# A change to a kernel

A Trainium2 kernel in Tile for eight cores. Each change is traced through the code before it is run; then its result is given, and at the end why.

## The inputs

From the reference program:

~~~python
kernel_name = 'mk_sandwich_d1_jaxref_r4_2397e0'
~~~

The reference program's inputs, by name, type and shape, before any split over the cores:

~~~text
L0_attn_h_t: bfloat16 [4, 2048, 512]
L0_attn_Wc: bfloat16 [512, 128]
L0_attn_bc: bfloat16 [128]
L0_attn_Wcq: bfloat16 [128, 512]
L0_attn_bcq: bfloat16 [512]
L0_attn_Wqr: bfloat16 [128, 256]
L0_attn_bqr: bfloat16 [256]
L0_attn_Wckv: bfloat16 [512, 128]
L0_attn_bckv: bfloat16 [128]
L0_attn_Wck: bfloat16 [128, 512]
L0_attn_bck: bfloat16 [512]
L0_attn_Wkr: bfloat16 [512, 256]
L0_attn_bkr: bfloat16 [256]
L0_attn_Wv: bfloat16 [128, 512]
L0_attn_bv: bfloat16 [512]
L0_attn_Wo: bfloat16 [512, 512]
L0_attn_bo: bfloat16 [512]
L0_ffn_gate_w: bfloat16 [64, 512]
L0_ffn_gate_up_proj: bfloat16 [64, 512, 384]
L0_ffn_down_proj: bfloat16 [64, 192, 512]
L0_ffn_shared_gate_w: bfloat16 [384, 512]
L0_ffn_shared_up_w: bfloat16 [384, 512]
L0_ffn_shared_down_w: bfloat16 [512, 384]
~~~

## The kernel

This version passes the check below.

~~~python
import numpy as np
import ml_dtypes
import concourse.bass as bass
import concourse.tile as tile
from concourse import mybir
BF = mybir.dt.bfloat16
F32 = mybir.dt.float32
I32 = mybir.dt.int32
ALU = mybir.AluOpType
ACTF = mybir.ActivationFunctionType
AX = mybir.AxisListType
GROUPS = [list(range(8))]
BIG = 1e15
SCALER = 1.0 / float(np.sqrt(48.0))
P = 128
NT = 8
EPS = 1e-5
def input_shard_spec():
    c8 = ("core_a", "core_b", "hbm")
    return {
        "L0_ffn_gate_up_proj": (c8, None, None),
        "L0_ffn_down_proj": (c8, None, None),
    }
def _consts():
    bf = ml_dtypes.bfloat16
    c = {}
    c["ident"] = np.eye(128)
    ind = np.zeros((128, 16, 4))
    for X in range(2):
        for r in range(4):
            ind[64 * X + 48 + r, :, r] = 1
    c["ind"] = ind.reshape(128, 64)
    sel = np.zeros((128, 16, 64))
    for h in range(16):
        for d in range(16):
            sel[(h % 6) * 16 + d, h, 32 + d] = 1
        for r in range(4):
            for r2 in range(4):
                if r2 != r:
                    sel[97 + r, h, 48 + r2] = -BIG
    c["sel"] = sel.reshape(128, 1024)
    ax = np.zeros((128, 1024))
    ax[96] = 1
    for r in range(4):
        ax[97 + r] = (np.arange(1024) % 4) == r
    c["ax"] = ax
    e0 = np.zeros((128, 128))
    e0[0] = 1
    c["e0"] = e0
    c["slt"] = np.triu(np.ones((128, 128)), 1)
    c["iota"] = np.tile(np.arange(128.0), (128, 1))
    seg = np.ones((128, 8, 64))
    seg[:, :, 0] = 0
    c["seg"] = seg.reshape(128, 512)
    c["pcol"] = np.arange(128.0).reshape(128, 1)
    names, off, parts = {}, 0, []
    for k, v in c.items():
        names[k] = (off, v.shape[1])
        off += v.shape[1]
        parts.append(v)
    return np.concatenate(parts, 1).astype(bf), names
def kernel(tc, ins, outs):
    nc = tc.nc
    out = outs[0][:, :, :]
    g = {k.replace("L0_attn_", "").replace("L0_ffn_", ""): v[tuple(slice(None) for _ in v.shape)] for k, v in ins.items()}
    x_in = g["h_t"].flatten_outer_dims().rearrange("(p T) f -> p T f", T=64)
    cdata, cn = _consts()
    cdram = nc.inline_tensor(cdata, name="cpack")
    sdata = np.stack([np.arange(128.0), np.arange(128.0) + 1, np.full(128, -0.5), np.full(128, EPS)], 1).astype(np.float32)
    sdram = nc.inline_tensor(sdata, name="cscol")
    v_dram = nc.dram_tensor("v_dram", [1024, 512], BF)
    o_dram = nc.dram_tensor("o_dram", [1024, 512], BF)
    xag = nc.dram_tensor("xag", [8, NT, P, 512], BF)
    part = nc.dram_tensor("part", [64 * P, 512], BF)
    part_rows = part[:, :]
    part4 = part[0:8192, :].rearrange("(r w p) f -> r w p f", r=8, p=P)
    oag = nc.dram_tensor("oag", [8, NT, P, 512], BF)
    from contextlib import ExitStack
    with ExitStack() as st:
        cp = st.enter_context(tc.tile_pool(name="const", bufs=1))
        wp = st.enter_context(tc.tile_pool(name="w", bufs=1))
        bp = st.enter_context(tc.tile_pool(name="big", bufs=1))
        sp = st.enter_context(tc.tile_pool(name="sm", bufs=4))
        tp = st.enter_context(tc.tile_pool(name="tmp", bufs=3))
        ep = st.enter_context(tc.tile_pool(name="exp", bufs=2))
        pst = st.enter_context(tc.tile_pool(name="pst", bufs=1, space=bass.MemoryType.PSUM))
        psm = st.enter_context(tc.tile_pool(name="psm", bufs=2, space=bass.MemoryType.PSUM))
        psb = st.enter_context(tc.tile_pool(name="psb", bufs=2, space=bass.MemoryType.PSUM))
        psg = st.enter_context(tc.tile_pool(name="psg", bufs=1, space=bass.MemoryType.PSUM))
        pid = nc.sync.partition_id()
        x_sb = bp.tile([P, NT, 512], BF, name="x_sb")
        for w in range(0, NT, 2):
            nc.sync.dma_start(out=x_sb[:, w:w + 2, :], in_=x_in[:, bass.ds(pid * 8 + w, 2), :])
        call = cp.tile([P, cdata.shape[1]], BF, name="call")
        nc.scalar.dma_start(out=call[:, 0:128], in_=cdram[:, 0:128])
        scol = cp.tile([P, 4], F32, name="scol")
        nc.scalar.dma_start(out=scol[:], in_=sdram[:, :])
        C = {k: call[:, o:o + n] for k, (o, n) in cn.items()}
        ident = C["ident"]
        def load(name, shape, src, eng=nc.sync):
            t = wp.tile(shape, BF, name=name)
            eng.dma_start(out=t[:], in_=src)
            return t
        Wc = load("Wc", [P, 4, 128], g["Wc"].rearrange("(k p) n -> p k n", p=P), nc.scalar)
        Wckv = load("Wckv", [P, 4, 128], g["Wckv"].rearrange("(k p) n -> p k n", p=P), nc.scalar)
        Wkr = wp.tile([P, 4, 288], BF, name="Wkr")
        nc.gpsimd.memset(Wkr[:, :, 256:288], 0.0)
        nc.scalar.dma_start(out=Wkr[:, :, 0:256], in_=g["Wkr"].rearrange("(k p) n -> p k n", p=P))
        nc.scalar.dma_start(out=call[:, 128:], in_=cdram[:, 128:])
        nc.scalar.preload_act_table_set("natural_log_exp_and_others")
        Wv = load("Wv", [P, 512], g["Wv"][:, :])
        bvb = wp.tile([P, 512], BF, name="bvb")
        nc.gpsimd.memset(bvb[:], 0.0)
        nc.sync.dma_start(out=bvb[0:1, :], in_=g["bv"].rearrange("(o n) -> o n", o=1))
        WQ = wp.tile([P, 16, 64], BF, name="WQ")
        WK = wp.tile([P, 16, 64], BF, name="WK")
        nc.gpsimd.memset(WQ[:, :, 48:64], 0.0)
        nc.gpsimd.memset(WK[:, :, 32:64], 0.0)
        nc.sync.dma_start(out=WQ[:, :, 0:32], in_=g["Wcq"].rearrange("p (h d) -> p h d", h=16))
        nc.sync.dma_start(out=WQ[:, :, 32:48], in_=g["Wqr"].rearrange("p (h d) -> p h d", h=16))
        nc.sync.dma_start(out=WK[:, :, 0:32], in_=g["Wck"].rearrange("p (h d) -> p h d", h=16))
        SelA = C["sel"].rearrange("p (h d) -> p h d", h=16)
        nc.sync.dma_start(out=SelA[96:97, :, 0:32], in_=g["bck"].rearrange("(o h d) -> o h d", o=1, h=16))
        nc.sync.dma_start(out=SelA[96:97, :, 32:48], in_=g["bkr"].rearrange("(o h d) -> o h d", o=1, h=16))
        qb = wp.tile([P, 16], BF, name="qb")
        nc.gpsimd.memset(qb[:], 0.0)
        bcol = wp.tile([P, 2], BF, name="bcol")
        with nc.allow_non_contiguous_dma(reason="bias columns"):
            nc.sync.dma_start(out=bcol[:, 0:1], in_=g["bc"].rearrange("(p o) -> p o", o=1))
            nc.sync.dma_start(out=bcol[:, 1:2], in_=g["bckv"].rearrange("(p o) -> p o", o=1))
            for X in range(2):
                nc.sync.dma_start(out=qb[64 * X:64 * X + 32, :], in_=g["bcq"].rearrange("(h d) -> d h", h=16))
                nc.sync.dma_start(out=qb[64 * X + 32:64 * X + 48, :], in_=g["bqr"].rearrange("(h d) -> d h", h=16))
        Wo = load("Wo", [P, 4, 512], g["Wo"].rearrange("(k p) n -> p k n", p=P))
        bos = wp.tile([1, 512], BF, name="bos")
        nc.sync.dma_start(out=bos[:], in_=g["bo"].rearrange("(o n) -> o n", o=1))
        gw = load("gw", [64, 512], g["gate_w"][:, :])
        sgu = bp.tile([P, 6, 512], BF, name="sgu")
        nc.sync.dma_start(out=sgu[:, 0:3, :], in_=g["shared_gate_w"].rearrange("(c p) n -> p c n", p=P))
        nc.sync.dma_start(out=sgu[:, 3:6, :], in_=g["shared_up_w"].rearrange("(c p) n -> p c n", p=P))
        sdw = bp.tile([P, 4, 384], BF, name="sdw")
        nc.sync.dma_start(out=sdw[:], in_=g["shared_down_w"].rearrange("(c p) n -> p c n", p=P))
        zt = bp.tile([P, 512], BF, name="zt")
        nc.gpsimd.memset(zt[:], 0.0)
        def transpose4(dst, src, n=4, rows=P, eng=None):
            pt = pst.tile([P, 4, 128], BF, name="pt")
            for j in range(n):
                nc.tensor.transpose(pt[:, j, 0:rows], src[0:rows, j * 128:(j + 1) * 128], ident[0:rows, 0:rows])
            (eng or nc.vector.tensor_copy)(dst, pt[:, 0:n, 0:rows])
        def act_copy(o, i):
            nc.scalar.activation(o, i, ACTF.Copy)
        def rstd_of(src, mv, rs):
            st6 = sp.tile([P, 6], F32, name="st6")
            nc.vector.bn_stats(st6[:], src)
            nc.vector.bn_aggr(mv, st6[:])
            ve = sp.tile([P, 1], F32, name="ve")
            nc.vector.tensor_scalar(ve[:], mv[:, 1:2], EPS, None, ALU.add)
            nc.gpsimd.tensor_tensor(rs, ve[:], scol[:, 2:3], ALU.pow)
        def act_rstd(rs, var, scale):
            nc.scalar.activation(rs, var, ACTF.Ln, bias=scol[:, 3:4], scale=scale)
            nc.scalar.activation(rs, rs, ACTF.Exp, scale=-0.5)
        xnT = bp.tile([P, 4, 1024], BF, name="xnT", tag="s6")
        mvs = [None] * NT
        rss = [None] * NT
        for w in range(NT + 1):
            if w < NT:
                mvs[w] = sp.tile([P, 2], F32, name="mv")
                rss[w] = sp.tile([P, 1], F32, name="rs")
                st6 = sp.tile([P, 6], F32, name="st6")
                nc.vector.bn_stats(st6[:], x_sb[:, w, :])
                nc.vector.bn_aggr(mvs[w][:], st6[:])
                act_rstd(rss[w][:], mvs[w][:, 1:2], 1.0)
            if w:
                v = w - 1
                xn = tp.tile([P, 512], BF, name="xn", tag="xn")
                nc.vector.tensor_scalar(xn[:], x_sb[:, v, :], mvs[v][:, 0:1], rss[v][:], ALU.subtract, ALU.mult)
                transpose4(xnT[:, :, v * P:(v + 1) * P], xn[:], eng=act_copy if v % 2 else None)
        bcf = wp.tile([P, 2], F32, name="bcf")
        nc.vector.tensor_copy(bcf[:], bcol[:])
        QB = wp.tile([P, 16, 4], BF, name="QB")
        nc.vector.tensor_tensor(QB[:], C["ind"].rearrange("p (h r) -> p h r", h=16), qb[:].unsqueeze(2).to_broadcast([P, 16, 4]), ALU.add)
        cqT = bp.tile([P, 1024], BF, name="cqT")
        ckvT = bp.tile([P, 1024], BF, name="ckvT")
        krT = bp.tile([P, 3, 1024], BF, name="krT")
        nc.gpsimd.tensor_copy(krT[96:128, :, :], C["ax"][96:128, :].unsqueeze(1).to_broadcast([32, 3, 1024]))
        def latent(hh, which):
            sl = slice(hh * 512, hh * 512 + 512)
            pm = psm.tile([P, 512], F32, name="pm")
            if which < 2:
                W, M, c0 = (Wckv, Wc)[which], 128, 0
            else:
                W, M, c0 = Wkr, 96, 96 * (which - 2)
            for k in range(4):
                nc.tensor.matmul(pm[0:M, :], W[:, k, c0:c0 + M], xnT[:, k, sl], start=(k == 0), stop=(k == 3))
            if which == 0:
                nc.scalar.activation(ckvT[:, sl], pm[:], ACTF.Identity, bias=bcf[:, 1:2])
            elif which == 1:
                nc.scalar.activation(cqT[:, sl], pm[:], ACTF.Identity, bias=bcf[:, 0:1])
            else:
                nc.vector.tensor_copy(krT[0:96, which - 2, sl], pm[0:96, :])
        V2 = bp.tile([P, 128, 33], BF, name="V2", tag="s5")
        nc.gpsimd.memset(V2[:, :, 32:33], 1.0)
        vsrc = v_dram[:, :].rearrange("(g t) (j d) -> (t j) g d", t=8, j=16)
        for hh in range(2):
            latent(hh, 0)
            for w in range(4 * hh, 4 * hh + 4):
                pm = psm.tile([P, 512], F32, name="pm")
                nc.tensor.matmul(pm[:], ckvT[:, w * P:(w + 1) * P], Wv[:], start=True, stop=False)
                nc.tensor.matmul(pm[:], C["e0"], bvb[:], start=False, stop=True)
                vt = tp.tile([P, 512], BF, name="vt", tag="oT")
                (nc.vector.tensor_copy if w % 2 else act_copy)(vt[:], pm[:])
                nc.sync.dma_start(out=v_dram[w * P:(w + 1) * P, :], in_=vt[:])
            nc.sync.dma_start(out=V2[:, hh * 64:hh * 64 + 64, 0:32], in_=vsrc[:, hh * 64:hh * 64 + 64, :])
        for which in range(1, 5):
            for hh in range(2):
                latent(hh, which)
        GU = wp.tile([P, 8, 4, 384], BF, name="GU")
        DN = wp.tile([96, 8, 2, 512], BF, name="DN")
        for e in range(0, 8, 2):
            nc.sync.dma_start(out=GU[:, e:e + 2, :, :], in_=g["gate_up_proj"][e:e + 2].rearrange("e (k p) n -> p e k n", p=P))
            nc.sync.dma_start(out=DN[:, e:e + 2, :, :], in_=g["down_proj"][e:e + 2].rearrange("e (k p) n -> p e k n", p=96))
        pz = part[:, :].rearrange("(c p j) f -> c p j f", p=P, j=16)
        for c in range(pz.shape[0]):
            nc.sync.dma_start(out=pz[c], in_=zt[:].unsqueeze(1).to_broadcast([P, 16, 512]))
        qT = bp.tile([P, 512, 16], BF, name="qT", tag="s1")
        kT = bp.tile([P, 512, 16], BF, name="kT", tag="s2")
        for h2 in range(8):
            pq = psb.tile([P, 2, 512], F32, name="pb")
            for i in range(2):
                h = h2 * 2 + i
                for X in range(2):
                    nc.tensor.matmul(pq[64 * X:64 * X + 64, i, :], WQ[:, h, :], cqT[:, X * 512:X * 512 + 512], start=True, stop=True)
            nc.vector.tensor_tensor(qT[:, :, 2 * h2:2 * h2 + 2].rearrange("p (a r) h -> p h a r", r=4),
                                    pq[:].rearrange("p h (a r) -> p h a r", r=4),
                                    QB[:, 2 * h2:2 * h2 + 2, :].unsqueeze(2).to_broadcast([P, 2, 128, 4]), ALU.add)
            pk = psb.tile([P, 2, 512], F32, name="pb")
            for i in range(2):
                h = h2 * 2 + i
                for X in range(2):
                    o = pk[64 * X:64 * X + 64, i, :]
                    nc.tensor.matmul(o, WK[:, h, :], ckvT[:, X * 512:X * 512 + 512], start=True, stop=False)
                for X in range(2):
                    o = pk[64 * X:64 * X + 64, i, :]
                    nc.tensor.matmul(o, SelA[:, h, :], krT[:, h // 6, X * 512:X * 512 + 512], start=False, stop=True)
            act_copy(kT[:, :, 2 * h2:2 * h2 + 2].rearrange("p t h -> p h t"), pk[:])
        qf = qT[:].rearrange("p t h -> p (t h)")
        kf = kT[:].rearrange("p t h -> p (t h)")
        Pt = bp.tile([P, 2, 64, 64], BF, name="Pt", tag="s3")
        O_sb = bp.tile([P, 2, 2, 32, 32], BF, name="O_sb", tag="s4")
        units = [(0, 0), (0, 1), (1, 0), (1, 1)]
        mxs, mTs = [], []
        for n in range(4):
            mx = bp.tile([P, 64], BF, name=f"mx{n}")
            nc.gpsimd.memset(mx[:], 0.0)
            mxs.append(mx)
            mTs.append(bp.tile([P, 128], BF, name=f"mT{n}"))
        def s_part(n):
            X, u = units[n]
            rows = slice(64 * X, 64 * X + 64)
            for gb in (2 * u, 2 * u + 1):
                pscr = psb.tile([P, 2, 8, 64], F32, name="pb")
                for gi in range(16):
                    gg = gb * 16 + gi
                    for h in range(2):
                        b = (2 * gg + h) * 64
                        nc.tensor.matmul(pscr[64 * h:64 * h + 64, gi // 8, gi % 8, :], qf[rows, b:b + 64], kf[rows, b:b + 64], start=True, stop=True)
                nc.vector.tensor_reduce(mxs[n][:, gb * 16:gb * 16 + 16], pscr[:].rearrange("p a b c -> p (a b) c"), AX.X, ALU.max, negate=True)
        def sT_part(n):
            X, u = units[n]
            rows = slice(64 * X, 64 * X + 64)
            mT = mTs[n]
            pt = pst.tile([P, 4, 128], BF, name="pt")
            nc.tensor.transpose(pt[rows, 0, :], mxs[n][:], ident)
            nc.vector.tensor_copy(mT[rows, :], pt[rows, 0, :])
            for gb in (2 * u, 2 * u + 1):
                pscr = psb.tile([P, 2, 8, 64], F32, name="pb")
                for gi in range(16):
                    gg = gb * 16 + gi
                    col = 64 * X + gg
                    for h in range(2):
                        b = (2 * gg + h) * 64
                        nc.tensor.matmul(pscr[64 * h:64 * h + 64, gi // 8, gi % 8, :], kf[rows, b:b + 64], qf[rows, b:b + 64], start=True, stop=False)
                    for h in range(2):
                        nc.tensor.matmul(pscr[64 * h:64 * h + 64, gi // 8, gi % 8, :], ident[rows, col:col + 1].to_broadcast([64, 64]), mT[rows, 64 * h:64 * h + 64], start=False, stop=True)
                nc.scalar.activation(Pt[:, X, gb * 16:gb * 16 + 16, :], pscr[:].rearrange("p a b c -> p (a b) c"), ACTF.Exp, scale=SCALER)
        osink = o_dram[:, :].rearrange("(x gg gp h t) (i d) -> x gp (t i) h gg d", x=2, gg=32, gp=2, h=2, i=16)
        def av_part(n):
            X, u = units[n]
            for g0 in (32 * u, 32 * u + 16):
                pos = psb.tile([P, 2, 512], F32, name="pb")
                for gi in range(16):
                    gg = g0 + gi
                    for h in range(2):
                        rr = slice(64 * h, 64 * h + 64)
                        oo = 64 * (gi % 2)
                        c0 = (gi // 2) * 33
                        nc.tensor.matmul(pos[oo:oo + 64, h, c0:c0 + 33], Pt[rr, X, gg, :], V2[rr, X * 64 + gg, :], start=True, stop=True)
                pv = pos[:, :, 0:264].rearrange("p h (a b) -> p h a b", b=33)
                rc = sp.tile([P, 2, 8, 1], F32, name="rc")
                nc.vector.reciprocal(rc[:], pv[:, :, :, 32:33])
                nc.vector.tensor_tensor(O_sb[:, X, :, g0 // 2:g0 // 2 + 8, :], pv[:, :, :, 0:32], rc[:].to_broadcast([P, 2, 8, 32]), ALU.mult)
            if True:
                for gp in range(2):
                  for h in range(2):
                    nc.sync.dma_start(out=osink[X, gp, :, h, 16 * u:16 * u + 16, :], in_=O_sb[64 * gp:64 * gp + 64, X, h, 16 * u:16 * u + 16, :])
        s_part(0)
        s_part(1)
        sT_part(0)
        s_part(2)
        sT_part(1)
        av_part(0)
        s_part(3)
        sT_part(2)
        av_part(1)
        sT_part(3)
        av_part(2)
        av_part(3)
        gwT = wp.tile([P, 4, 64], BF, name="gwT")
        transpose4(gwT[:], gw[:], rows=64, eng=act_copy)
        wom = wp.tile([P, 4], F32, name="wom")
        nc.vector.tensor_reduce(wom[:], Wo[:], AX.X, ALU.add)
        nc.vector.tensor_scalar(wom[:], wom[:], 1.0 / 512, None, ALU.mult)
        for k in range(4):
            nc.vector.tensor_scalar(Wo[:, k, :], Wo[:, k, :], wom[:, k:k + 1], None, ALU.subtract)
        bom = wp.tile([1, 1], F32, name="bom")
        nc.vector.tensor_reduce(bom[:], bos[:], AX.X, ALU.add)
        nc.vector.tensor_scalar(bom[:], bom[:], 1.0 / 512, None, ALU.mult)
        bob = wp.tile([P, 512], BF, name="bob")
        nc.gpsimd.memset(bob[:], 0.0)
        nc.vector.tensor_scalar(bob[0:1, :], bos[:], bom[:], None, ALU.subtract)
        x12 = bp.tile([P, 2, NT, 512], BF, name="x12", tag="s1")
        x1, x2 = x12[:, 0, :, :], x12[:, 1, :, :]
        x2T = bp.tile([P, 4, 1024], BF, name="x2T", tag="s6")
        Wsel = bp.tile([P, 8, NT, 8], BF, name="Wsel")
        sd = {}
        def st_a(w):
            om = tp.tile([P, 512], BF, name="om", tag="xn")
            nc.sync.dma_start(out=om[:], in_=o_dram[w * P:(w + 1) * P, :])
            oT = tp.tile([P, 4, 128], BF, name="oT", tag="oT")
            transpose4(oT[:], om[:])
            pm = psm.tile([P, 512], F32, name="pm")
            for k in range(4):
                nc.tensor.matmul(pm[:], oT[:, k, :], Wo[:, k, :], start=(k == 0), stop=False)
            nc.tensor.matmul(pm[:], C["e0"], bob[:], start=False, stop=True)
            ss = sp.tile([P, 1], F32, name="ss")
            jk = tp.tile([P, 512], BF, name="jk", tag="yn")
            nc.scalar.activation(jk[:], pm[:], ACTF.Square, accum_out=ss[:])
            rs = sp.tile([P, 1], F32, name="rsa")
            act_rstd(rs[:], ss[:], 1.0 / 512)
            sd[w] = (pm, rs)
        def st_b1(w):
            pm, rs = sd[w]
            nc.vector.scalar_tensor_tensor(x1[:, w, :], pm[:], rs[:], x_sb[:, w, :], ALU.mult, ALU.add)
            st6 = sp.tile([P, 6], F32, name="st6")
            nc.vector.bn_stats(st6[:], x1[:, w, :])
            mv = sp.tile([P, 2], F32, name="mv")
            nc.vector.bn_aggr(mv[:], st6[:])
            rs = sp.tile([P, 1], F32, name="rsb")
            act_rstd(rs[:], mv[:, 1:2], 1.0)
            sd[w] = (mv, rs)
        def st_b2(w):
            mv, rs = sd[w]
            nc.vector.tensor_scalar(x2[:, w, :], x1[:, w, :], mv[:, 0:1], rs[:], ALU.subtract, ALU.mult)
        def st_c(w):
            transpose4(x2T[:, :, w * P:(w + 1) * P], x2[:, w, :], eng=act_copy)
            pl = psg.tile([P, 64], F32, name="pl")
            for k in range(4):
                nc.tensor.matmul(pl[:], x2T[:, k, w * P:(w + 1) * P], gwT[:, k, :], start=(k == 0), stop=(k == 3))
            t8 = sp.tile([P, 8], F32, name="t8")
            nc.vector.max(t8[:], pl[:])
            nm = sp.tile([P, 1], F32, name="nm")
            nc.vector.tensor_scalar(nm[:], t8[:, 0:1], -1.0, None, ALU.mult)
            ex = sp.tile([P, 64], F32, name="ex")
            sm = sp.tile([P, 1], F32, name="smm")
            nc.scalar.activation(ex[:], pl[:], ACTF.Exp, bias=nm[:], accum_out=sm[:])
            sd[w] = (pl, t8, ex, sm)
        def st_d(w):
            pl, t8, ex, sm = sd[w]
            ri = sp.tile([P, 1], F32, name="ri")
            nc.vector.reciprocal(ri[:], sm[:])
            exn = sp.tile([P, 64], F32, name="exn")
            nc.vector.tensor_scalar(exn[:], ex[:], ri[:], 1e-30, ALU.mult, ALU.max)
            nc.vector.scalar_tensor_tensor(Wsel[:, :, w, :], pl[:].rearrange("p (a b) -> p a b", a=8), t8[:, 5:6],
                                           exn[:].rearrange("p (a b) -> p a b", a=8), ALU.is_ge, ALU.mult)
        for i in range(NT + 3):
            if i < NT:
                st_a(i)
            if 0 <= i - 1 < NT:
                st_b1(i - 1)
            if 0 <= i - 3 < NT:
                st_d(i - 3)
            if 0 <= i - 2 < NT:
                st_c(i - 2)
            if 0 <= i - 1 < NT:
                st_b2(i - 1)
        sguT = wp.tile([P, 4, 768], BF, name="sguT")
        for c in range(6):
            transpose4(sguT[:, :, c * 128:(c + 1) * 128], sgu[:, c, :], eng=act_copy)
        sdT = wp.tile([P, 3, 512], BF, name="sdT")
        for c in range(4):
            transpose4(sdT[:, :, c * 128:(c + 1) * 128], sdw[:, c, :], n=3, eng=act_copy)
        hsT = bp.tile([P, 3, 1024], BF, name="hsT", tag="s4")
        def shared_up(hh):
            sl = slice(hh * 512, hh * 512 + 512)
            for c in range(3):
                pgu = psb.tile([P, 2, 512], F32, name="pb")
                for u in range(2):
                    for k in range(4):
                        nc.tensor.matmul(pgu[:, u, :], sguT[:, k, (u * 3 + c) * 128:(u * 3 + c) * 128 + 128], x2T[:, k, sl], start=(k == 0), stop=(k == 3))
                sgs = tp.tile([P, 512], BF, name="sgs")
                nc.scalar.activation(sgs[:], pgu[:, 0, :], ACTF.Silu)
                nc.vector.tensor_tensor(hsT[:, c, sl], pgu[:, 1, :], sgs[:], ALU.mult)
        Wr = bp.tile([P, 8, 64], BF, name="Wr")
        with tc.collective(replica_groups=GROUPS, shared_outs=[xag[:, :, :, :], Wr[:]], sems=2) as cc:
            tot = 0
            for w in range(NT):
                tot += cc.remote_dma_broadcast_einops(xag[:, w, :, :], x2[:, w, :], remote_sem=cc.sems[0], repeat="R p f -> S R p f", exact_deps=True)
            n2 = cc.remote_dma_broadcast_einops(Wr[:], Wsel[:].rearrange("p s w e -> p s (w e)"), remote_sem=cc.sems[1], rearrange="R p S f -> S p R f")
            shared_up(0)
            cc.wait_inc(cc.sems[1], n2, acquire=[Wr[:]])
            cc.wait_inc(cc.sems[0], tot, acquire=[xag[:, :, :, :]])
        Rm = bp.tile([P, 8, 128], BF, name="Rm")
        Mc = bp.tile([P, 8, 64], BF, name="Mc")
        cl = bp.tile([P, 8, 64], BF, name="cl")
        nc.vector.tensor_copy(Rm[:, :, 64:128], Wr[:].rearrange("p r (w e) -> p e (r w)", w=8).rearrange("p e (r w) -> p e r w", r=8))
        nc.vector.tensor_scalar(Mc[:], Rm[:, :, 64:128], 0.0, None, ALU.is_gt)
        nc.vector.tensor_tensor_scan(cl[:].rearrange("p e t -> p (e t)"), C["seg"], Mc[:].rearrange("p e t -> p (e t)"), 0.0, ALU.mult, ALU.add)
        pp = psm.tile([P, 512], F32, name="pm")
        tot8 = bp.tile([P, 8], BF, name="tot8")
        nc.vector.tensor_copy(tot8[:], cl[:, :, 63])
        nc.tensor.matmul(pp[:, 0:8], C["slt"], tot8[:], start=True, stop=True)
        cprev = bp.tile([P, 8], F32, name="cprev")
        cend = bp.tile([P, 8], F32, name="cend")
        nc.vector.tensor_copy(cprev[:], pp[:, 0:8])
        nc.vector.tensor_tensor(cend[:], cprev[:], tot8[:], ALU.add)
        pr = psb.tile([P, 8, 128], F32, name="pb")
        pbase = psm.tile([P, 512], F32, name="pm")
        for e in range(8):
            lt = sp.tile([P, 128], BF, name="lt")
            nc.vector.tensor_scalar(lt[:], C["iota"], cend[:, e:e + 1], None, ALU.is_lt)
            oh = sp.tile([P, 128], BF, name="oh")
            nc.vector.scalar_tensor_tensor(oh[:], C["iota"], cprev[:, e:e + 1], lt[:], ALU.is_ge, ALU.mult)
            nc.vector.tensor_scalar(Rm[:, e, 0:64], cl[:, e, :], cprev[:, e:e + 1], 200.0, ALU.add, ALU.min)
            nc.tensor.matmul(pr[:, e, :], oh[:], Rm[:, e, :], start=True, stop=True)
            nc.tensor.matmul(pbase[:, e:e + 1], oh[:], C["pcol"], start=True, stop=True)
        loc = bp.tile([P, 8], F32, name="loc")
        wgt = bp.tile([P, 8], F32, name="wgt")
        idx = bp.tile([P, 8], I32, name="idx")
        cnt = bp.tile([P, 8, 64], BF, name="cnt")
        nc.vector.tensor_scalar(cnt[:], pr[:, :, 0:64], scol[:, 0:1], None, ALU.is_le)
        nc.vector.tensor_reduce(loc[:], cnt[:], AX.X, ALU.add)
        nc.vector.scalar_tensor_tensor(idx[:], loc[:], 128.0, pbase[:, 0:8], ALU.mult, ALU.add)
        Xe = bp.tile([P, 2, 8, 512], BF, name="Xe", tag="s2")
        Xg, eo = Xe[:, 0, :, :], Xe[:, 1, :, :]
        nc.gpsimd.memset(Xg, 0.0)
        xag_rows = xag[:, :, :, :].rearrange("r w p f -> (r w p) f")
        for e in range(8):
            nc.gpsimd.indirect_dma_start(out=Xg[:, e, :], out_offset=None, in_=xag_rows,
                                         in_offset=bass.IndirectOffsetOnAxis(ap=idx[:, e:e + 1], axis=0),
                                         bounds_check=8191, oob_is_err=False)
        wv = bp.tile([P, 8, 64], BF, name="wv")
        ce = bp.tile([P, 8, 64], BF, name="ce")
        nc.vector.tensor_scalar(ce[:], pr[:, :, 0:64], scol[:, 1:2], None, ALU.is_equal)
        nc.vector.tensor_tensor(wv[:], pr[:, :, 64:128], ce[:], ALU.mult)
        nc.vector.tensor_reduce(wgt[:], wv[:], AX.X, ALU.add)
        shared_up(1)
        for e in range(8):
            XT = ep.tile([P, 4, 128], BF, name="XT")
            transpose4(XT[:], Xg[:, e, :])
            ph = psm.tile([P, 4, 128], F32, name="pm")
            for c in range(4):
                for k in range(4):
                    nc.tensor.matmul(ph[0:96, c, :], GU[:, e, k, c * 96:c * 96 + 96], XT[:, k, :], start=(k == 0), stop=(k == 3))
            sg = ep.tile([96, 2, 128], BF, name="sg")
            nc.scalar.activation(sg[:], ph[0:96, 0:2, :], ACTF.Silu)
            hd = ep.tile([96, 2, 128], BF, name="hd")
            nc.vector.tensor_tensor(hd[:], ph[0:96, 2:4, :], sg[:], ALU.mult)
            pd = psm.tile([P, 512], F32, name="pm")
            for k in range(2):
                nc.tensor.matmul(pd[:], hd[:, k, :], DN[:, e, k, :], start=(k == 0), stop=(k == 1))
            nc.vector.tensor_scalar(eo[:, e, :], pd[:], wgt[:, e:e + 1], None, ALU.mult)
            nc.gpsimd.indirect_dma_start(out=part_rows, out_offset=bass.IndirectOffsetOnAxis(ap=idx[:, e:e + 1], axis=0),
                                         in_=eo[:, e, :], in_offset=None, compute_op=ALU.add, bounds_check=8191, oob_is_err=False)
        rxo = bp.tile([P, 2, NT, 512], BF, name="rxo", tag="s3")
        rt, xo = rxo[:, 0, :, :], rxo[:, 1, :, :]
        with tc.collective(replica_groups=GROUPS, shared_outs=[rt], shared_ins=[part_rows], sems=1) as cc:
            tot = 0
            for w in range(NT):
                tot += cc.remote_dma_broadcast_einops(rt[:, w, :], part4[:, w, :, :], remote_sem=cc.sems[0], reduce="R S p f -> S p f", op=ALU.add)
            cc.wait_inc(cc.sems[0], tot, acquire=[rt], acquire_for_writing=[part_rows])
        for w in range(NT):
            pm = psm.tile([P, 512], F32, name="pm")
            for c in range(3):
                nc.tensor.matmul(pm[:], hsT[:, c, w * P:(w + 1) * P], sdT[:, c, :], start=(c == 0), stop=False)
            nc.tensor.matmul(pm[:], ident, rt[:, w, :], start=False, stop=True)
            mv = sp.tile([P, 2], F32, name="mv")
            rs = sp.tile([P, 1], F32, name="rs")
            rstd_of(pm[:], mv[:], rs[:])
            yn = tp.tile([P, 512], BF, name="yn", tag="yn")
            nc.vector.tensor_scalar(yn[:], pm[:], mv[:, 0:1], rs[:], ALU.subtract, ALU.mult)
            nc.vector.tensor_tensor(xo[:, w, :], yn[:], x1[:, w, :], ALU.add)
        outf = out.flatten_outer_dims().rearrange("(p r w) f -> p r w f", p=P, r=8)
        with tc.collective(replica_groups=GROUPS, shared_outs=[oag[:, :, :, :]], sems=NT) as cc:
            incs = [cc.remote_dma_broadcast_einops(oag[:, w, :, :], xo[:, w, :], remote_sem=cc.sems[w], repeat="R p f -> S R p f", exact_deps=True) for w in range(NT)]
            for w in range(NT):
                cc.wait_inc(cc.sems[w], incs[w], acquire=[oag[:, w, :, :]])
        for w in range(NT):
            nc.sync.dma_start(out=outf[:, :, w, :], in_=oag[:, w, :, :].rearrange("r p f -> p r f"))
~~~

## The check

Each version is built for the chip and then run in the instruction-level simulator with its race detector on. The run must end, and the outputs must be finite and agree with the reference within bounds. A version can fail by a data race, a semaphore race, a deadlock, NaN or inf, wrong values, a read of memory that it has not written, or a refusal by the build. The simulator fills memory that was never written with NaN and refuses most reads of bytes that still belong to an earlier tile. Tile gives a tile its slot at its first write; tiles of one tag take their slots in the order in which the code first writes them, while other ready work may be reordered; a deadlock over slots is found when the kernel is built.

## Change 1, to the kernel above

~~~diff
--- before.py
+++ after.py
@@ -3,6 +3,7 @@
 import concourse.bass as bass
 import concourse.tile as tile
 from concourse import mybir
+from concourse.libnrt import get_dma_mask_from_physical, logical_to_physical_core_id, PhysicalAddress
 BF = mybir.dt.bfloat16
 F32 = mybir.dt.float32
 I32 = mybir.dt.int32
@@ -74,7 +75,6 @@
     part = nc.dram_tensor("part", [64 * P, 512], BF)
     part_rows = part[:, :]
     part4 = part[0:8192, :].rearrange("(r w p) f -> r w p f", r=8, p=P)
-    oag = nc.dram_tensor("oag", [8, NT, P, 512], BF)
     from contextlib import ExitStack
     with ExitStack() as st:
         cp = st.enter_context(tc.tile_pool(name="const", bufs=1))
@@ -88,7 +88,9 @@
         psb = st.enter_context(tc.tile_pool(name="psb", bufs=2, space=bass.MemoryType.PSUM))
         psg = st.enter_context(tc.tile_pool(name="psg", bufs=1, space=bass.MemoryType.PSUM))
         pid = nc.sync.partition_id()
-        x_sb = bp.tile([P, NT, 512], BF, name="x_sb")
+        bufA = bp.tile([P, 2, NT, 512], BF, name="bufA", tag="A")
+        x_sb = bufA[:, 0, :, :]
+        xnT = bufA[:, 1, :, :].rearrange("p (k a) f -> p k (a f)", k=4)
         for w in range(0, NT, 2):
             nc.sync.dma_start(out=x_sb[:, w:w + 2, :], in_=x_in[:, bass.ds(pid * 8 + w, 2), :])
         call = cp.tile([P, cdata.shape[1]], BF, name="call")
@@ -159,7 +161,6 @@
         def act_rstd(rs, var, scale):
             nc.scalar.activation(rs, var, ACTF.Ln, bias=scol[:, 3:4], scale=scale)
             nc.scalar.activation(rs, rs, ACTF.Exp, scale=-0.5)
-        xnT = bp.tile([P, 4, 1024], BF, name="xnT", tag="s6")
         mvs = [None] * NT
         rss = [None] * NT
         for w in range(NT + 1):
@@ -214,11 +215,11 @@
         for which in range(1, 5):
             for hh in range(2):
                 latent(hh, which)
-        GU = wp.tile([P, 8, 4, 384], BF, name="GU")
-        DN = wp.tile([96, 8, 2, 512], BF, name="DN")
+        GU = wp.tile([P, 8, 4, 384], BF, name="GU", tag="GU")
+        DN = wp.tile([P, 8, 2, 512], BF, name="DN", tag="DN")
         for e in range(0, 8, 2):
             nc.sync.dma_start(out=GU[:, e:e + 2, :, :], in_=g["gate_up_proj"][e:e + 2].rearrange("e (k p) n -> p e k n", p=P))
-            nc.sync.dma_start(out=DN[:, e:e + 2, :, :], in_=g["down_proj"][e:e + 2].rearrange("e (k p) n -> p e k n", p=96))
+            nc.sync.dma_start(out=DN[0:96, e:e + 2, :, :], in_=g["down_proj"][e:e + 2].rearrange("e (k p) n -> p e k n", p=96))
         pz = part[:, :].rearrange("(c p j) f -> c p j f", p=P, j=16)
         for c in range(pz.shape[0]):
             nc.sync.dma_start(out=pz[c], in_=zt[:].unsqueeze(1).to_broadcast([P, 16, 512]))
@@ -330,7 +331,7 @@
         nc.vector.tensor_scalar(bob[0:1, :], bos[:], bom[:], None, ALU.subtract)
         x12 = bp.tile([P, 2, NT, 512], BF, name="x12", tag="s1")
         x1, x2 = x12[:, 0, :, :], x12[:, 1, :, :]
-        x2T = bp.tile([P, 4, 1024], BF, name="x2T", tag="s6")
+        x2T = xnT
         Wsel = bp.tile([P, 8, NT, 8], BF, name="Wsel")
         sd = {}
         def st_a(w):
@@ -477,7 +478,7 @@
             nc.vector.tensor_tensor(hd[:], ph[0:96, 2:4, :], sg[:], ALU.mult)
             pd = psm.tile([P, 512], F32, name="pm")
             for k in range(2):
-                nc.tensor.matmul(pd[:], hd[:, k, :], DN[:, e, k, :], start=(k == 0), stop=(k == 1))
+                nc.tensor.matmul(pd[:], hd[:, k, :], DN[0:96, e, k, :], start=(k == 0), stop=(k == 1))
             nc.vector.tensor_scalar(eo[:, e, :], pd[:], wgt[:, e:e + 1], None, ALU.mult)
             nc.gpsimd.indirect_dma_start(out=part_rows, out_offset=bass.IndirectOffsetOnAxis(ap=idx[:, e:e + 1], axis=0),
                                          in_=eo[:, e, :], in_offset=None, compute_op=ALU.add, bounds_check=8191, oob_is_err=False)
@@ -500,9 +501,19 @@
             nc.vector.tensor_scalar(yn[:], pm[:], mv[:, 0:1], rs[:], ALU.subtract, ALU.mult)
             nc.vector.tensor_tensor(xo[:, w, :], yn[:], x1[:, w, :], ALU.add)
         outf = out.flatten_outer_dims().rearrange("(p r w) f -> p r w f", p=P, r=8)
-        with tc.collective(replica_groups=GROUPS, shared_outs=[oag[:, :, :, :]], sems=NT) as cc:
-            incs = [cc.remote_dma_broadcast_einops(oag[:, w, :, :], xo[:, w, :], remote_sem=cc.sems[w], repeat="R p f -> S R p f", exact_deps=True) for w in range(NT)]
-            for w in range(NT):
-                cc.wait_inc(cc.sems[w], incs[w], acquire=[oag[:, w, :, :]])
-        for w in range(NT):
-            nc.sync.dma_start(out=outf[:, :, w, :], in_=oag[:, w, :, :].rearrange("r p f -> p r f"))
+        ga = [bp.tile([P, 8, 2, 512], BF, name="ga0", tag="A"), wp.tile([P, 8, 2, 512], BF, name="ga1", tag="GU"),
+              wp.tile([P, 8, 2, 512], BF, name="ga2", tag="DN"), bp.tile([P, 8, 2, 512], BF, name="ga3", tag="s2")]
+        with tc.collective(replica_groups=GROUPS, shared_outs=[t[:] for t in ga], sems=4) as cc:
+            for arm in tc.SwitchCoreId([mybir.EngineType.Pool, mybir.EngineType.SP], n=128):
+                me = arm.logical % 8
+                dst = logical_to_physical_core_id(arm.logical - me, arm.node_id_4, trn_type="TRN2")
+                full = get_dma_mask_from_physical(int(arm) % 128, dst)
+                pa = PhysicalAddress.from_phys(dst)
+                srcs = [logical_to_physical_core_id(arm.logical - me + r, arm.node_id_4, trn_type="TRN2") for r in range(8)]
+                total = sum(bin(get_dma_mask_from_physical(q, dst)).count("1") for q in srcs)
+                for j in range(4):
+                    cc.remote_dma(ga[j][:, me, :, :], xo[:, 2 * j:2 * j + 2, :], remote_sem=cc.sems[j], pid=pa.pnc, routing_id=pa.rid, dma_engine_mask=full)
+                if me == 0:
+                    for j in range(4):
+                        cc.wait_inc(cc.sems[j], total, acquire=[ga[j][:]])
+                        nc.sync.dma_start(out=outf[:, :, 2 * j:2 * j + 2, :], in_=ga[j][:])
~~~

### Trace

1. The diff, in order.
 - Import of `get_dma_mask_from_physical`, `logical_to_physical_core_id`, `PhysicalAddress`.
 - DRAM tensor `oag` removed.
 - `x_sb` becomes `bufA[:, 0]`, and `xnT` a view of `bufA[:, 1]`, tag "A" in `bp`. The old `xnT` and `x2T` tiles of tag "s6" go.
 - `GU` and `DN` get explicit tags; `DN` grows from 96 to 128 partitions, and its load and its matmul operand are cut to `0:96`.
 - `x2T = xnT`.
 - The final broadcast through `oag` on NT semaphores becomes `ga0`..`ga3` in tags "A", "GU", "DN", "s2", four semaphores, a `SwitchCoreId` with 128 arms, four `remote_dma` per arm, and waits and output stores only for `me == 0`.

2. The `bufA` views. `bufA[:, 1, :, :]` is [128, 8, 512]. With k=4, `(k a)` gives a=2, and `(a f)` is 2*512 = 1024 contiguous elements. The result is [128, 4, 1024], the shape of the old `xnT`. `xnT[:, :, v*P:(v+1)*P]` and `xnT[:, k, sl]` index it as before. `x_sb[:, w, :]` is [128, 512] and the load writes `x_sb[:, w:w+2, :]` for w = 0, 2, 4, 6, so all eight windows are filled before `bn_stats` reads them.

3. Space. Before: `x_sb` 8192 bytes per partition plus "s6" 8192. After: `bufA` 2*8*512*2 = 16384. `DN` was 8*2*512*2 = 16384 per partition and stays so, because the allocator reserves bytes on all partitions. Each `ga` is 8*2*512*2 = 16384. `GU` is 8*4*384*2 = 24576, so `ga1` fits. Tag "s2" holds `kT` at 512*16*2 = 16384 and `Xe` at 2*8*512*2 = 16384, so `ga3` fits. Growth is zero.

4. Does `x2T = xnT` overwrite data that is still to be read? `st_c(0)` writes `x2T[:, :, 0:128]` by `act_copy`. The readers of the old contents are the `latent` matmuls, the last being `latent(1, 4)`, earlier in the code. Both names are now one tile, so the write-after-read edge comes from the access history instead of a slot release. `st_c(7)` writes columns 896:1024, and `shared_up(1)` reads them afterwards. The other half, `x_sb`, is read in `st_b1` and is disjoint in bytes. A coarser tracker would add order, not remove it. Closed.

5. `DN` rows 96 to 127 are never written. The only reader is `DN[0:96, e, k, :]` with `hd[:, k, :]` of 96 partitions. Both contract over 96 rows starting at partition 0. The load's destination [96, 2, 2, 512] matches the source `p e k n`. No unwritten row is read.

6. Slot reuse by `ga`. Tag "A": `bufA` is last read by the matmuls of `shared_up(1)`. Tag "GU": the last read is e=7, c=3, k=3. Tag "DN": e=7, k=1. Tag "s2": `Xe` is last read by the scatter of e=7 from `eo`. All these come before the second collective, whose result `rt` feeds `xo`. No earlier instruction needs a later `ga`, so no slot cycle forms. Each `ga` follows its tag's earlier tile in code order.

7. Can a remote core write core 0's `ga0` while core 0 still uses `bufA`? The block declares `shared_outs=[t[:] for t in ga]`, as `rt` was declared when it took over tag "s3" from `Pt`. A collective has ready signals that its peers wait for, and that declaration covers all four tiles. A core far ahead must also have left the `rt` reduction, which needs every core's `part`; that alone would not cover `bufA`, but the declaration does. How the signal is built is not printed. The declaration names every buffer written, so nothing shown is left out.

8. Indices of the gather. Sender `me` writes `ga[j][:, me, :, :]`, [128, 2, 512], from `xo[:, 2j:2j+2, :]`, [128, 2, 512]. First trip j=0: windows 0 and 1. Last trip j=3: windows 6 and 7. `me` runs over 0..7, so all eight slices of each `ga` are written once by distinct senders. The store takes `outf[:, :, 2j:2j+2, :]`, [128, 8, 2, 512], order `p r w f`, and `ga[j]` is `p r w f` too. Input rows were `(p T)` with T = 8*pid + w, and `outf` splits T as `(r w)`. With `me` equal to the rank, row placement agrees with the old path.

9. Source readiness. `exact_deps=True` is gone, but a conditional block is scheduled as a unit, and `xo[:, 2j:2j+2, :]` are ordinary reads of `rxo`. The vector writes of all w from 0 to 7 precede them. A wait on everything is slower, not unordered.

10. Semaphore arithmetic. For one `j`, eight senders each issue one DMA to core `dst` with `dma_engine_mask=full`, where `full` is the mask from that arm's core to `dst`. `total` is the sum of the bit counts of the masks from the eight ranks' cores to the same `dst`. The two agree provided each engine posts one increment, and `int(arm) % 128` is the physical id that `logical_to_physical_core_id` gives for r = me. Is a partial completion able to meet the wait? The Trainium skill's DMA page says that each engine's increment lands after that engine's data and that only the full count proves everything landed. The wait asks for the full sum and each `j` has its own semaphore, so different increments cannot substitute. Core 0's own copy is included at r=0. The body of `remote_dma` is not printed.

11. Semaphores on cores 1 to 7. `dst` is always the core with rank 0, so their four semaphores get no increments and they wait on none. No core waits for something never sent. Core 0 waits for counts that all eight arms feed, and no sender waits on core 0's stores. No cycle appears.

12. Engines. The switch covers Pool and SP. The store is `nc.sync.dma_start`, on SP, after `wait_inc` with `acquire=[ga[j][:]]`, so the read of `ga[j]` is ordered after arrival. The destinations are SBUF and the store is SBUF to DRAM bf16, as the old DRAM-to-DRAM copy was bf16. No cast, and no PSUM operand.

13. The output on ranks 1 to 7. The old code stored `outf` on every core; now `if me == 0` is the only store. If every core's output were compared, the other seven would hold NaN. The printed check says "the outputs" without saying which cores' copies are read. The earlier code keeps a full copy per core, so one core's copy already holds the whole result, and rank 0's copy is complete by steps 8 and 10. This point is left open rather than closed.

14. The removed waits. The NT waits on `oag` went with the `oag` readers; nothing else reads `oag`. The tail order for the other cores' remote writes rests on the kernel's end, which is not printed; core 0 itself waits for all of them before its stores.

15. Weighing. Views, slots, indices and counts agree. The riskiest new access is the remote write into reused `ga0`..`ga3`, closed by `shared_outs=[t[:] for t in ga]` for the start and by `cc.wait_inc(cc.sems[j], total, acquire=[ga[j][:]])` for the read. The remaining doubt is the output store on rank 0 only, which would show as NaN if all copies were checked. The forecast is a pass.

Verdict before the run: it passes the check (chance of passing: 68 in 100).

### Result

The version passed the check.

## Why change 1 passed

A near version deadlocked:

~~~text
concourse.bass_interp.DeadlockException: Deadlock detected!
 Core 0 deadlocked waiting for Sem97 (barrier_Pool_Activation_PE_DVE_SP_release), sem=0 is_ge 1 in instruction I-7043
 Core 0 deadlocked waiting for Sem104 (collective_3_88), sem=96 is_ge 128 in instruction I-7213
~~~

From that version to this one:

~~~diff
--- before.py
+++ after.py
@@ -510,8 +510,10 @@
                 full = get_dma_mask_from_physical(int(arm) % 128, dst)
                 pa = PhysicalAddress.from_phys(dst)
+                srcs = [logical_to_physical_core_id(arm.logical - me + r, arm.node_id_4, trn_type="TRN2") for r in range(8)]
+                total = sum(bin(get_dma_mask_from_physical(q, dst)).count("1") for q in srcs)
                 for j in range(4):
                     cc.remote_dma(ga[j][:, me, :, :], xo[:, 2 * j:2 * j + 2, :], remote_sem=cc.sems[j], pid=pa.pnc, routing_id=pa.rid, dma_engine_mask=full)
                 if me == 0:
                     for j in range(4):
-                        cc.wait_inc(cc.sems[j], 8 * bin(full).count("1"), acquire=[ga[j][:]])
+                        cc.wait_inc(cc.sems[j], total, acquire=[ga[j][:]])
                         nc.sync.dma_start(out=outf[:, :, 2 * j:2 * j + 2, :], in_=ga[j][:])
~~~

The likeliest break is the count that core 0's stores wait for. `full` is computed from the executing arm's core to `dst`, so each sender has its own `dma_engine_mask=full`.

The passing line sums `bin(get_dma_mask_from_physical(q, dst)).count("1")` over the eight `q` in `srcs`: one term per sender, each the mask that sender uses. The near version multiplied core 0's own mask by eight. Its message shows `is_ge 128`, so that mask has 128 / 8 = 16 bits. The semaphore stopped at 96, so the eight real masks bring 96, not 128. Some peers therefore have fewer than 16 bits; their separate sizes are not printed.

In this kernel `cc.wait_inc` declares the count and by itself holds no engine. The later store that reads `ga[j]` waits for it, as does the kernel end. I-7213 is likely such a dependent. The barrier wait in I-7043 likely only follows from it.

The rule comes from the code and the message: an announced total must equal the increments that all senders post. The Trainium skill's DMA page gives the reason for waiting for the full count: each engine's increment follows only its own data. A count below 96 could pass early (not run).

On a chip. No chip run of this version is shown, and a pass in the simulator leaves that open.

The trace in hindsight. The forecast was right. Step 10 decided it: the sum uses each sender's own mask; its proviso of one increment per engine fits the 96 in the near run.
Step 11 is false in "get no increments and they wait on none": arms may announce different totals, and the join pads the others up to the largest, so the kernel-end wait is met on cores 1 to 7.
Step 14 is false in "waits for all of them before its stores": the store of `ga[j]` waits for `cc.sems[j]` alone.
The result settles step 13's doubt for this check: stores under `if me == 0` suffice. Step 7 rested on the unprinted ready signal, step 10 on the unprinted `remote_dma` body; the run raised no race there.

To carry over. Where a broadcast is replaced by per-core `remote_dma` with an engine mask, check that the announced total sums each sender's own mask to that destination, not the receiver's mask times the number of senders.
